# A change to a kernel

A Trainium2 kernel in raw Bass. Each change is traced through the code before it is run; then its result is given, and at the end why.

## The inputs

From the reference program:

~~~python
kernel_name = 'mk_xattn_ffn_d1_seqx_r4_dc12c7'
~~~

The reference program's inputs, by name, type and shape:

~~~text
x: float32 [16, 256, 512]
ctx_2048: float32 [16, 256, 512]
L0_xattn_Wq: float32 [512, 2048]
L0_xattn_Wk: float32 [512, 2048]
L0_xattn_Wv: float32 [512, 2048]
L0_xattn_Wo: float32 [2048, 512]
L0_ffn_w_gate: float32 [2048, 512]
L0_ffn_w_up: float32 [2048, 512]
L0_ffn_w_down: float32 [512, 2048]
~~~

## The kernel

This version passes the check below. Parts that the changes do not touch are left out, as marked.

~~~python
import numpy as np
import concourse.bass as bass
from concourse import mybir
from contextlib import ExitStack
F32 = mybir.dt.float32
F16 = mybir.dt.float16
BF16 = mybir.dt.bfloat16
FP8 = mybir.dt.float8e4
I32 = mybir.dt.int32
ALU = mybir.AluOpType
ACT = mybir.ActivationFunctionType
AX_X = mybir.AxisListType.X
P = 128
B, S, D, H, HD, I = 16, 256, 512, 16, 128, 2048
BLOCK = 32
NBLK = D // BLOCK
KC = D // P
QUAD = 4
NQ = B * H // QUAD
QPB = H // QUAD
ROWS = S // QPB
TILES = B * S // P
CHUNKS = I // 512
FFN_TILES = 48
FFN_FROM, FFN_TO = QPB, QPB + FFN_TILES
WCHUNK = 8192
OFF_V = QUAD * 2 * KC * P
OFF_O = OFF_V + 2 * KC * 256
PIECE = 1024
PIECES = WCHUNK // PIECE
X_SCALE, W_SCALE, V_SCALE, P_SCALE, C_SCALE = 8.0, 128.0, 8.0, 4096.0, 16.0
QK_OUT = HD ** -0.25 / (X_SCALE * W_SCALE)
V_OUT = V_SCALE / (X_SCALE * W_SCALE)
C_OUT = C_SCALE / (P_SCALE * V_SCALE)
O_OUT = 1.0 / (C_SCALE * W_SCALE)
EXP_MASK = 0x7F800000
TINY = 2.0 ** -100
PARTS = ((0, 0), (0, 1), (1, 0))
def build(nc, xq, kvt, wattn, wffn, xtok, out):
    x1s = nc.dram_tensor("x1_scratch", (B, 2, P, D), F32, kind="Internal").ap()
    wqs = nc.dram_tensor("ffn_scratch", (FFN_TILES, P, 4 * P), BF16, kind="Internal").ap()
    ctx = ExitStack()
    with ctx:
        def sb(name, cols, dt, rows=P):
            return ctx.enter_context(nc.sbuf_tensor(name, [rows, cols], dt))
        def bank(name):
            return ctx.enter_context(nc.psum_tensor(name, [P, 512], F32))
        def sem(name):
            return ctx.enter_context(nc.semaphore(name))
# ... lines 50 to 97 left out
        def carve(cols, dt=F32):
            at = places[0]
            places[0] += cols * mybir.dt.size(dt) // 4
            assert places[0] <= 2 * WCHUNK
            t = space[:, at:places[0]]
            return t if dt == F32 else t.bitcast(dt)
        xres = carve(D)
        sil = carve(2 * 512)
        inter = carve(4 * 512)
        iq = carve(4 * 512, BF16)
        iqT = carve(2 * 512, BF16)
        i8 = carve(2 * 512, FP8)
        i_amax, i_pow, i_inv, i_scale = carve(32), carve(32), carve(32), carve(32, BF16)
        FW = 2 * 2 * WCHUNK
        fw = wall[:, FW:FW + FFN_TILES * 512].bitcast(BF16)
        bS, bQK, bC, bV, bPT, bO, bX, bW = [bank(n) for n in
                                            ("b_s", "b_qk", "b_c", "b_v", "b_pt", "b_o", "b_x", "b_w")]
# ... lines 115 to 120 left out
        names = """waited ident_ready zeroed first_x_loaded first_kv_loaded
# ... lines 122 to 125 left out
            qk_done qk_hi qk_lo c_done c_hi c_lo v_done v_hi v_lo pt_done pt_hi pt_lo o_done o_added
            acc_loaded x1_stored
            ffn_loaded ffn_amax ffn_pow ffn_scale ffn_inv ffn_y ffn_exp ffn_magic ffn_add ffn_sub ffn_clip ffn_q
            ffn_tr ffn_moved ffn_stored ffn_resident
            tile_loaded res_loaded t_sum t_mean t_square t_step t_rstd t_xn
            x_amax_done x_pow_done x_scale_done x_inv_done x_round x_clip x_q t_tr t_moved
            gu_done silu_done inner_done i_amax_done i_pow_done i_inv_done i_round i_clip i_q
            i_tr i_moved d_done out_ready out_stored"""
        sm = {n: sem(n) for n in names.split()}
        sm["first_loaded"] = [sem(f"first_loaded{pc}") for pc in range(PIECES)]
        block = ctx.enter_context(nc.Block())
        def wait_apart(eng, name, value):
            eng.wait_ge(sm[name], value)
            eng.sem_inc(sm["waited"], 1)
        def par_tile(buf, n):
            return buf[:, bass.ds((n & 4) * 512, 2048)].rearrange("p (t c h f) -> p t c h f", t=2, c=KC, h=2)
        def prep_slot(buf, m, part):
            v = buf[:, :].rearrange("p (u c h z f) -> p u z h c f", u=4, c=KC, h=2, z=2)
            return v[:, bass.ds((m >> 1) & 3, 1), bass.ds(m & 1, 1), part, :, :].rearrange("p u z c f -> p (u z c) f")
        def attn_w(n, part, off, size):
            return wall[:, bass.ds((n & 3) * (2 * WCHUNK) + part * WCHUNK + off, size)]
# ... lines 147 to 152 left out
        def first_slot(buf, tile_, part):
            return buf[:, tile_ * 1024:(tile_ + 1) * 1024].rearrange("p (c h f) -> p h c f", c=KC, h=2)[:, part]
        def first_kv(m):
            return first_kv_rows[:, m * KC * ROWS:(m + 1) * KC * ROWS].rearrange("p (c f) -> p c f", c=KC)
        def half(buf, part, size=512):
            return buf[:, part * size:(part + 1) * size]
        def by_block(t):
            return t.rearrange("p (e b) -> p b e", b=NBLK)
# ... lines 161 to 165 left out
        def _(eng):
# ... lines 167 to 196 left out
            def load_tile(dst, t, done):
                eng.wait_ge(sm["x1_stored"], 16 * ((t >> 1) + 1))
                eng.dma_start(dst, x1s.rearrange("b t p d -> (b t) p d")[bass.ds(t, 1), :, :]
                              .rearrange("g p f -> p (g f)")).then_inc(done, 16)
            load_tile(xt, 0, sm["tile_loaded"])
            def load_resident(w0, w1, quads):
                eng.wait_ge(sm["v_done"], 4 * quads)
                eng.wait_ge(sm["o_done"], 4 * quads)
                eng.dma_start(fw[:, w0 * 512:w1 * 512].rearrange("p (w f) -> p w f", w=w1 - w0),
                              wqs[w0:w1].rearrange("w p f -> p w f")).then_inc(sm["ffn_resident"], 16)
            load_resident(0, 32, NQ - 1)
            eng.wait_ge(sm["ffn_resident"], 16)
            eng.wait_ge(sm["t_xn"], 1)
            load_tile(xt, 1, sm["tile_loaded"])
            load_resident(32, FFN_TILES, NQ)
            eng.wait_ge(sm["o_done"], 4 * NQ + 4)
            load_tile(xres, 0, sm["res_loaded"])
            eng.wait_ge(sm["t_xn"], 2)
# ... lines 215 to 227 left out
                load_tile(xres, t + 1, sm["res_loaded"])
# ... lines 229 to 236 left out
        def _(eng):
# ... lines 238 to 247 left out
            def load_x(r):
                eng.dma_start(xrow[:, :], xq[bass.ds((r + QPB) & (NQ - 1), 1), :, :].rearrange("g p f -> p (g f)")
                              ).then_inc(sm["x_loaded"], 16)
            def load_kv(r):
                eng.dma_start(kvrow[:, :], kvt[bass.ds((r + QPB) & (NQ - 1), 1), :, :].rearrange("g p f -> p (g f)")
                              ).then_inc(sm["kv_loaded"], 16)
            def rstd(rows, width, aggr, step, done, m):
                def then(ins, k):
                    ins.then_inc(sm[step], 1)
                    wait_apart(eng, step, 5 * m + k)
                wait_apart(eng, aggr, m + 1)
                r = [rs[0:rows, width * a:width * (a + 1)] for a in range(6)]
                var = mv[0:rows, 1:2 * width:2]
                half_, eps = [powers[0:rows, a:a + 1].to_broadcast([rows, width]) for a in range(2)]
                then(eng.tensor_tensor(r[1], var, eps, ALU.add), 1)
                then(eng.tensor_tensor(r[2], r[1], half_, ALU.pow), 2)
                then(eng.tensor_tensor(r[3], r[2], r[2], ALU.mult), 3)
                then(eng.tensor_tensor(r[4], r[3], r[1], ALU.mult), 4)
                then(eng.tensor_scalar(r[5], r[4], -0.5, 1.5, ALU.mult, ALU.add), 5)
                eng.tensor_tensor(r[0], r[2], r[5], ALU.mult).then_inc(sm[done], 1)
# ... lines 268 to 283 left out
            def mean(t):
                wait_apart(eng, "t_sum", t + 1)
                eng.tensor_scalar(ts[:, 1:2], ts[:, 0:1], -1.0 / D, 0.0, ALU.mult, ALU.add).then_inc(sm["t_mean"], 1)
# ... lines 287 to 302 left out
            def x_rescale(t):
                wait_apart(eng, "x_clip", t + 1)
                eng.tensor_tensor(grid(xq_b), grid(xq_b), spread(x_scale), ALU.mult).then_inc(sm["x_q"], 1)
            def batch(s, ffn=False, more=True, prepare=True):
                for q in range(QPB):
                    n = 4 * s + q
                    if prepare:
                        prep(n)
                    if ffn:
                        round_ffn(n - FFN_FROM)
                    if q == 0:
                        slot = acc[:, bass.ds((s & 1) * 2 * D, 2 * D)].rearrange("p (t d) -> p t d", t=2)
                        if not isinstance(s, int) or s > 0:
                            wait_apart(eng, "o_added", 16 * s + 4)
                            eng.dma_start(x1s[bass.ds(s - 1, 1), :, :, :].rearrange("b t p d -> p (b t) d"), slot
                                          ).then_inc(sm["x1_stored"], 16)
                            wait_apart(eng, "x1_stored", 16 * s)
                        if more:
                            eng.dma_start(slot, xtok[bass.ds(s + 1, 1), :, :, :].rearrange("b t p d -> p (b t) d")
                                          ).then_inc(sm["acc_loaded"], 16)
            load_x(0)
            load_kv(0)
            slot1 = acc[:, 2 * D:4 * D].rearrange("p (t d) -> p t d", t=2)
            eng.dma_start(slot1, xtok[0].rearrange("t p d -> p t d")).then_inc(sm["acc_loaded"], 16)
            rstd(P, 2, "first_aggr", "first_step", "first_rstd", 0)
            batch(0)
            batch(1, ffn=True)
            with eng.Fori(2, 13) as s:
# ... lines 331 to 341 left out
            eng.dma_start(x1s[B - 1].rearrange("t p d -> p t d"),
                          acc[:, 0:2 * D].rearrange("p (t d) -> p t d", t=2)).then_inc(sm["x1_stored"], 16)
            eng.wait_ge(sm["x1_stored"], 16 * B)
            def tile(t, ahead=True, more=True):
                if ahead:
                    mean(t + 2)
                if more:
                    x_round(t + 1)
                if ahead:
                    tile_rstd(t + 2)
                if more:
                    x_rescale(t + 1)
            with eng.Fori(0, TILES - 2) as t:
                tile(t)
            tile(TILES - 2, ahead=False)
        @block.scalar
        def _(eng):
            def hi(dst, src, scale, ready, value, done):
                eng.wait_ge(sm[ready], value)
                eng.activation(dst, src, ACT.Copy, scale=scale).then_inc(sm[done], 1)
            def split_piece(chunk, pc):
                if isinstance(chunk, int) and chunk == 0:
                    eng.wait_ge(sm["first_loaded"][pc], 16)
                else:
                    eng.wait_ge(sm[f"stage_loaded{pc % 2}"], 16 * ((chunk - 1) * (PIECES // 2) + pc // 2 + 1))
                eng.activation(piece(chunk, pc, 0), staged(chunk, pc), ACT.Copy,
                               scale=W_SCALE).then_inc(sm["piece_hi"], 1)
# ... lines 369 to 374 left out
            def quad(n, front=True, split=False, ffn=False, prepare=True):
                for k in range(QUAD):
                    i = 4 * n + k
                    if front or k == 0:
                        eng.wait_ge(sm["max_done"], i + 1)
                        eng.wait_ge(sm["pt_done"], i)
                        for q in range(2):
                            last = eng.activation(half(prob, q, 256), half(bS, q, 256), ACT.Exp,
                                                  bias=nmax[:, q:q + 1], scale=1.0, accum_out=rsum[:, q:q + 1])
                        last.then_inc(sm["exp_done"], 1)
                    if front:
                        hi(half(qk, 0), bQK[:, :], QK_OUT, "qk_done", i + 1, "qk_hi")
                    if front or k < 2:
                        hi(half(cbuf, 2 * ((k + 2) % 4), 256), bC[:, 0:256], C_OUT, "c_done", i + 1, "c_hi")
                    if front:
                        hi(half(vbuf, 2 * k, 256), bV[:, 0:256], V_OUT, "v_done", i + 1, "v_hi")
                    if prepare and k == 1:
                        x_prep(n)
                    if prepare and k == 2:
                        kv_prep(n)
                    if ffn and k == 0:
                        w = n - FFN_FROM - 1
                        eng.wait_ge(sm["ffn_tr"], w + 1)
                        if not isinstance(w, int) or w > 0:
                            eng.wait_ge(sm["ffn_stored"], 16 * w)
                        eng.activation(wt[:, :], pW, ACT.Copy).then_inc(sm["ffn_moved"], 1)
                    if front or k == 0:
                        hi(half(probT, 0), bPT[:, :], 1.0, "pt_done", i + 1, "pt_hi")
                    if split:
                        split_piece(n + 1, 2 * k)
                        split_piece(n + 1, 2 * k + 1)
            def tile_sum(t):
                eng.wait_ge(sm["tile_loaded"], 16 * (t + 1))
                eng.activation(xdump, xt, ACT.Identity, accum_out=ts[:, 0:1]).then_inc(sm["t_sum"], 1)
            def tile_square(t):
                eng.wait_ge(sm["t_mean"], t + 1)
                eng.activation(xdump, xt, ACT.Square, bias=ts[:, 1:2], accum_out=ts[:, 2:3]
                               ).then_inc(sm["t_square"], 1)
            def tile_apply(t):
                eng.wait_ge(sm["t_rstd"], t + 1)
                if not isinstance(t, int) or t > 0:
                    eng.wait_ge(sm["x_round"], t)
                eng.activation(xn, xt, ACT.Identity, bias=ts[:, 4:5], scale=ts[:, 3:4]).then_inc(sm["t_xn"], 1)
            eng.preload_act_table(ACT.Exp)
            for pc in range(2):
                split_piece(0, pc)
            for m in range(QPB):
                hi(prep_slot(kvT, m, 0), first_kv(m), X_SCALE, "first_kv_loaded", 16, "first_kv_hi")
            for pc in range(2, 4):
                split_piece(0, pc)
            for tile_ in range(2):
                hi(first_slot(xT, tile_, 0), first_bank[tile_][:, :].rearrange("p (c f) -> p c f", c=KC), X_SCALE,
                   "first_tr", tile_ + 1, "first_hi")
            for pc in range(4, PIECES):
                split_piece(0, pc)
            quad(0, split=True)
            with eng.Fori(1, 3) as n:
                quad(n, split=True)
            quad(3)
# ... lines 434 to 442 left out
            tile_square(0)
            quad(NQ - 2, prepare=False)
            tile_apply(0)
            tile_sum(1)
            quad(NQ - 1, prepare=False)
            tile_square(1)
            quad(NQ, front=False, prepare=False)
            eng.preload_act_table(ACT.Silu)
            def move_x(t):
                eng.wait_ge(sm["t_tr"], t + 1)
                eng.activation(xqT, pX, ACT.Copy).then_inc(sm["t_moved"], 1)
            def move_inner(c, k):
                eng.wait_ge(sm["i_tr"], c + 1)
                eng.activation(half(iqT, k % 2), pI[k % 2], ACT.Copy).then_inc(sm["i_moved"], 1)
            def tile(t, front=True, back=True, ahead=True, more=True):
                for k in range(CHUNKS):
                    u = 4 * t + k
                    if front:
                        eng.wait_ge(sm["gu_done"], u + 1)
                        eng.activation(half(sil, k % 2), gate[k % 2][:, :], ACT.Silu).then_inc(sm["silu_done"], 1)
                    if more and k == 3:
                        move_x(t + 1)
                    if back:
                        move_inner(u - 4, k)
                    if ahead and k == 0:
                        tile_sum(t + 2)
                    if ahead and k == 1:
                        tile_square(t + 2)
                    if ahead and k == 3:
                        tile_apply(t + 2)
            move_x(0)
            tile_apply(1)
            tile(0, back=False)
            with eng.Fori(1, TILES - 2) as t:
                tile(t)
            tile(TILES - 2, ahead=False)
            tile(TILES - 1, ahead=False, more=False)
            tile(TILES, front=False, ahead=False, more=False)
        @block.vector
        def _(eng):
            eng.wait_ge(sm["ident_ready"], 6)
            def lo(dst, src, hi_part, scale, ready, value, done):
                eng.wait_ge(sm[ready], value)
                eng.scalar_tensor_tensor(out=dst, in0=src, scalar=scale, in1=hi_part,
                                         op0=ALU.mult, op1=ALU.subtract).then_inc(sm[done], 1)
            def split_piece(chunk, pc):
                g = chunk * PIECES + pc
                lo(piece(chunk, pc, 1), staged(chunk, pc), piece(chunk, pc, 0),
                   W_SCALE, "piece_hi", g + 1, "piece_lo")
# ... lines 492 to 496 left out
            def apply(dst, src, rows, tile_=0):
                return eng.tensor_scalar(dst, src, mv[0:rows, 2 * tile_:2 * tile_ + 1], rs[0:rows, tile_:tile_ + 1],
                                         ALU.subtract, ALU.mult)
# ... lines 500 to 536 left out
            def quad(n, front=True, split=False, ffn=False, prepare=True):
                w = n - FFN_FROM
                for k in range(QUAD):
                    i = 4 * n + k
                    if front or k == 0:
                        eng.wait_ge(sm["s_done"], i + 1)
                        eng.tensor_reduce(nmax[:, :], bS[:, :].rearrange("p (q f) -> p q f", q=2), AX_X, ALU.max,
                                          negate=True).then_inc(sm["max_done"], 1)
                    if prepare and k == 0:
                        x_stats(n)
                    if prepare and k == 1:
                        x_apply(n)
                    if ffn and k == 0:
                        ffn_scales(w)
                    if front or k == 0:
                        eng.wait_ge(sm["exp_done"], i + 1)
                        eng.reciprocal(rrec[:, :], rsum[:, :]).then_inc(sm["rec_done"], 1)
                        eng.wait_ge(sm["rec_done"], i + 1)
                        for q in range(2):
                            last = eng.tensor_scalar(half(prob, q, 256), half(prob, q, 256), rrec[:, q:q + 1], P_SCALE,
                                                     ALU.mult, ALU.mult)
                        last.then_inc(sm["norm_done"], 1)
                    if front:
                        lo(half(qk, 1), bQK[:, :], half(qk, 0), QK_OUT, "qk_hi", i + 1, "qk_lo")
                    if ffn and k == 1:
                        ffn_y(w)
                    if front or k < 2:
                        s = 2 * ((k + 2) % 4)
                        lo(half(cbuf, s + 1, 256), bC[:, 0:256], half(cbuf, s, 256), C_OUT, "c_hi", i + 1, "c_lo")
                    if front:
                        lo(half(vbuf, 2 * k + 1, 256), bV[:, 0:256], half(vbuf, 2 * k, 256), V_OUT,
                           "v_hi", i + 1, "v_lo")
                    if prepare and k == 1:
                        x_lo(n)
                    if prepare and k == 2:
                        kv_lo(n)
                    if front or k == 0:
                        lo(half(probT, 1), bPT[:, :], half(probT, 0), 1.0, "pt_hi", i + 1, "pt_lo")
                    if isinstance(n, int) and n == 0:
                        eng.sem_inc(sm["o_added"], 1)
                    else:
                        eng.wait_ge(sm["o_done"], i + 1)
                        eng.wait_ge(sm["o_added"], i)
                        if k == 0:
                            eng.wait_ge(sm["acc_loaded"], 16 * (((n - 1) >> 2) + 1))
                        a = acc[:, bass.ds((((n + 3) >> 2) & 1) * (2 * D) + (k % 2) * D, D)]
                        eng.scalar_tensor_tensor(out=a, in0=bO[:, :], scalar=O_OUT, in1=a, op0=ALU.mult, op1=ALU.add
                                                 ).then_inc(sm["o_added"], 1)
                    if split:
                        split_piece(n + 1, 2 * k)
                        split_piece(n + 1, 2 * k + 1)
            def powers_of(amax, pw, ready, m, done):
                eng.wait_ge(sm[ready], m + 1)
                eng.tensor_scalar(pw.bitcast(I32), amax.bitcast(I32), EXP_MASK, None, ALU.bitwise_and
                                  ).then_inc(sm[done], 1)
# ... lines 592 to 595 left out
            def scale_of(pw, scale):
                return eng.tensor_scalar(scale, pw, 16.0, None, ALU.mult)
# ... lines 598 to 603 left out
            def x_inverse(t):
                inverse_of(x_pow, x_inv, "x_pow_done", t, "x_inv_done")
                scale_of(x_pow, x_scale).then_inc(sm["x_scale_done"], 1)
# ... lines 607 to 617 left out
            for tile_ in range(2):
                last = eng.bn_aggr(mv[:, 2 * tile_:2 * tile_ + 2], stat[:, 6 * tile_:6 * tile_ + 6])
            last.then_inc(sm["first_aggr"], 1)
            for pc in range(2):
                split_piece(0, pc)
            eng.wait_ge(sm["first_rstd"], 1)
            for tile_ in range(2):
                apply(half(first_norm, tile_), half(first_x, tile_), P, tile_).then_inc(sm["first_xn"], 1)
            for m in range(QPB):
                lo(prep_slot(kvT, m, 1), first_kv(m), prep_slot(kvT, m, 0), X_SCALE,
                   "first_kv_hi", m + 1, "first_lo")
            for pc in range(2, 4):
                split_piece(0, pc)
            for tile_ in range(2):
                lo(first_slot(xT, tile_, 1), first_bank[tile_][:, :].rearrange("p (c f) -> p c f", c=KC),
                   first_slot(xT, tile_, 0), X_SCALE, "first_hi", tile_ + 1, "first_lo")
            for pc in range(4, PIECES):
                split_piece(0, pc)
            quad(0, split=True)
            with eng.Fori(1, 3) as n:
                quad(n, split=True)
            quad(3)
# ... lines 640 to 660 left out
            def i_reduce(v, v2):
                eng.wait_ge(sm["inner_done"], 2 * v + 2)
                eng.tensor_reduce(i_amax, pair_of(inter, v2).rearrange("p (c e b) -> p c b e", c=2, b=NBLK), AX_X,
                                  ALU.max, apply_absolute_value=True).then_inc(sm["i_amax_done"], 1)
            def i_round(v, v2):
                wait_apart(eng, "i_inv_done", v + 1)
                eng.tensor_tensor(pair_tile(i8), pair_tile(pair_of(inter, v2)), pair_spread(i_inv), ALU.mult,
                                  saturate=False).then_inc(sm["i_round"], 1)
            def i_clip(v, v2):
                eng.wait_ge(sm["i_round"], v + 1)
                if not isinstance(v, int) or v >= 2:
                    wait_apart(eng, "i_tr", 2 * v - 2)
                elif v < 2:
                    eng.sem_inc(sm["waited"], 1)
                eng.tensor_scalar(pair_of(iq, v2), i8, 7.5 / 64, -7.5 / 64, ALU.min, ALU.max).then_inc(sm["i_clip"], 1)
            def i_rescale(v, v2):
                eng.wait_ge(sm["i_clip"], v + 1)
                eng.tensor_tensor(pair_tile(pair_of(iq, v2)), pair_tile(pair_of(iq, v2)), pair_spread(i_scale),
                                  ALU.mult).then_inc(sm["i_q"], 1)
            def inner(t, k):
                eng.wait_ge(sm["silu_done"], 4 * t + k + 1)
                eng.tensor_tensor(half(inter, k), up[k % 2][:, :], half(sil, k % 2), ALU.mult
                                  ).then_inc(sm["inner_done"], 1)
            def final(t):
                eng.wait_ge(sm["d_done"], t + 1)
                eng.wait_ge(sm["res_loaded"], 16 * (t + 1))
                eng.tensor_tensor(xres, bO[:, :], xres, ALU.add).then_inc(sm["out_ready"], 1)
            def tile(t, front=True, before=True, out=True, more=True):
                b, a = 2 * t - 1, 2 * t
                if front:
                    inner(t, 0)
                if more:
                    x_reduce(t + 1)
                if out:
                    final(t - 2)
                if before:
                    i_round(b, 1)
                if more:
                    x_power(t + 1)
                if front:
                    inner(t, 1)
                if before:
                    i_clip(b, 1)
                if more:
                    x_inverse(t + 1)
                if front:
                    i_reduce(a, 0)
                if before:
                    i_rescale(b, 1)
                if not front:
                    return
                powers_of(i_amax, i_pow, "i_amax_done", a, "i_pow_done")
                inner(t, 2)
                inverse_of(i_pow, i_inv, "i_pow_done", a, "i_inv_done")
                scale_of(i_pow, i_scale)
                if more:
                    x_clip(t + 1)
                i_round(a, 0)
                inner(t, 3)
                i_clip(a, 0)
                i_reduce(a + 1, 1)
                i_rescale(a, 0)
                powers_of(i_amax, i_pow, "i_amax_done", a + 1, "i_pow_done")
                inverse_of(i_pow, i_inv, "i_pow_done", a + 1, "i_inv_done")
                scale_of(i_pow, i_scale)
            tile(0, before=False, out=False)
            tile(1, out=False)
            with eng.Fori(2, TILES - 1) as t:
                tile(t)
            tile(TILES - 1, more=False)
            tile(TILES, front=False, more=False)
            final(TILES - 1)
        @block.tensor
        def _(eng):
            eng.wait_ge(sm["ident_ready"], 6)
            eng.wait_ge(sm["zeroed"], 3)
            def product(out, pairs):
                for a, (l, r) in enumerate(pairs):
                    last = eng.matmul(out, l, r, start=(a == 0), stop=(a == len(pairs) - 1))
                return last
# ... lines 741 to 744 left out
                    last = eng.transpose(bX[:, c * ROWS:(c + 1) * ROWS], xnorm[:, c * P:(c + 1) * P],
                                         ident[0:ROWS, 0:ROWS])
                last.then_inc(sm["x_tr"], 1)
            def quad(n, front=True, ffn=False, prepare=True):
                xb, kb = par_tile(xT, n), par_tile(kvT, n)
                for k in range(QUAD):
                    i = 4 * n + k
# ... lines 752 to 756 left out
                                (qk[:, a * 512 + q * P:a * 512 + (q + 1) * P], qk[:, b * 512 + 256:b * 512 + 512])
                                for a, b in PARTS])
                        last.then_inc(sm["s_done"], 1)
                    if isinstance(n, int) and n == 0:
                        eng.wait_ge(sm["piece_lo"], k + 1)
                    if front:
                        for which, src in ((0, xb), (1, kb)):
                            last = product(half(bQK, which, 256).rearrange("p (t f) -> p t f", t=2), [
                                (attn_w(n, a, ((k * 2 + which) * KC + c) * P, P), src[:, :, c, b, :])
                                for c in range(KC) for a, b in PARTS])
                        last.then_inc(sm["qk_done"], 1)
                    if front or k < 2:
# ... lines 769 to 774 left out
                             probT[:, b * 512 + kt * 256:b * 512 + (kt + 1) * 256])
                            for kt in range(2) for a, b in PARTS])
                        last.then_inc(sm["c_done"], 1)
                    if isinstance(n, int) and n == 0:
                        eng.wait_ge(sm["piece_lo"], 5 + k // 2)
                    if front:
                        last = product(bV[:, 0:256], [
                            (kb[:, k % 2, c, a, :], attn_w(n, b, OFF_V + ((k // 2) * KC + c) * 256, 256))
                            for c in range(KC) for a, b in PARTS])
                        last.then_inc(sm["v_done"], 1)
                    if prepare and k == 1:
# ... lines 786 to 802 left out
                        eng.sem_inc(sm["o_done"], 1)
                        continue
                    eng.wait_ge(sm["o_added"], i)
                    if not front:
                        eng.wait_ge(sm["c_lo"], min(i, 4 * NQ + 2))
                    last = product(bO[:, :], [
                        (cbuf[:, (s * 2 + a) * 256 + (k % 2) * P:(s * 2 + a) * 256 + (k % 2 + 1) * P],
                         attn_w(n, b, OFF_O + s * 512, 512))
                        for s in (2 * (k // 2), 2 * (k // 2) + 1) for a, b in PARTS])
                    last.then_inc(sm["o_done"], 1)
            for tile_ in range(2):
                eng.wait_ge(sm["first_xn"], tile_ + 1)
                for c in range(KC):
                    last = eng.transpose(first_bank[tile_][:, c * P:(c + 1) * P],
                                         first_norm[:, tile_ * D + c * P:tile_ * D + (c + 1) * P], ident[:, :])
                last.then_inc(sm["first_tr"], 1)
            def ready(n, chunks):
                eng.wait_ge(sm["x_lo"], n)
                eng.wait_ge(sm["kv_lo"], n)
                eng.wait_ge(sm["piece_lo"], chunks * PIECES)
            eng.wait_ge(sm["first_lo"], QPB + 2)
            quad(0)
            with eng.Fori(1, 3) as n:
                ready(n, n + 1)
                quad(n)
            ready(3, QPB)
            quad(3)
            ready(FFN_FROM, QPB)
            quad(FFN_FROM)
            ready(FFN_FROM + 1, QPB)
            quad(FFN_FROM + 1, ffn=True)
            with eng.Fori(FFN_FROM + 2, FFN_TO + 1) as n:
                ready(n, QPB)
                quad(n, ffn=True)
            with eng.Fori(FFN_TO + 1, NQ - 4) as n:
                ready(n, QPB)
                quad(n)
            with eng.Fori(NQ - 4, NQ) as n:
                quad(n, prepare=False)
# ... lines 842 to 849 left out
            def ffn_rhs(tile0, c):
                return (fw[:, tile0 * 512:(tile0 + 4) * 512]
                        .rearrange("p (r c f) -> p r c f", r=4, c=4)[:, :, c, :])
# ... lines 853 to 871 left out
            def down(t, k):
                eng.wait_ge(sm["i_moved"], 4 * t + k + 1)
                if k == 0 and (not isinstance(t, int) or t > 0):
                    eng.wait_ge(sm["out_ready"], t)
                for c in range(4):
                    last = eng.matmul(bO[:, :], iqT[:, (k % 2) * 512 + c * P:(k % 2) * 512 + (c + 1) * P],
                                      ffn_rhs(32 + 4 * k, c), start=(k == 0 and c == 0), stop=(k == 3 and c == 3))
                if k == 3:
                    last.then_inc(sm["d_done"], 1)
            def tile(t, front=True, back=True, older=True, more=True):
                for k in range(CHUNKS):
                    if front:
                        gate_up(t, k)
                    if more and k == 3:
                        tile_transpose(t + 1)
                    if back:
                        inner_transpose(t - 1, k)
                    if k == 0 and older:
                        down(t - 2, 3)
                    if k > 0 and back:
                        down(t - 1, k - 1)
            tile_transpose(0)
            eng.wait_ge(sm["ffn_resident"], 32)
            tile(0, back=False, older=False)
            tile(1, older=False)
            with eng.Fori(2, TILES - 1) as t:
                tile(t)
            tile(TILES - 1, more=False)
            tile(TILES, front=False, more=False)
            down(TILES - 1, 3)
def kernel(x, ctx_2048, L0_xattn_Wq, L0_xattn_Wk, L0_xattn_Wv, L0_xattn_Wo,
# ... lines 903 to 905 left out
    def interleave(a, axis):
        s = a.shape
        a = a.reshape(s[:axis] + (s[axis] // D, NBLK, BLOCK) + s[axis + 1:])
        return np.swapaxes(a, axis + 1, axis + 2).reshape(s)
# ... lines 910 to 914 left out
    qkw = np.stack([wq, wk]).reshape(2, KC, P, QPB, QUAD, HD).transpose(3, 2, 4, 0, 1, 5)
    vw = np.asarray(L0_xattn_Wv).reshape(KC, P, QPB, 2, 256).transpose(2, 1, 3, 0, 4)
    ow = np.roll(interleave(np.asarray(L0_xattn_Wo), 1).reshape(QPB, QUAD, HD, D), 1, axis=0).transpose(0, 2, 1, 3)
    wattn = np.concatenate([a.reshape(QPB, P, -1) for a in (qkw, vw, ow)], axis=2)
    wattn = wattn.reshape(QPB, P, PIECES, PIECE).transpose(0, 2, 1, 3).reshape(QPB * PIECES, P, PIECE)
    rows = [interleave(interleave(np.asarray(w), 0), 1).reshape(16, P, D) for w in (L0_ffn_w_gate, L0_ffn_w_up)]
    down = interleave(interleave(np.asarray(L0_ffn_w_down), 0), 1)
    down = down.reshape(KC, P, CHUNKS, 512).transpose(2, 0, 1, 3).reshape(16, P, 512)
# ... lines 923 to 927 left out
    for name, a in arrays.items():
        arrays[name] = a = np.ascontiguousarray(a)
        args.append(nc.dram_tensor(name, a.shape, mybir.dt.from_np(a.dtype), kind="ExternalInput").ap())
    out = nc.dram_tensor("out", (TILES, P, D), F32, kind="ExternalOutput").ap()
# ... lines 932 to 936 left out
~~~

## The check

Each version is built for the chip and then run in the instruction-level simulator with its race detector on. The run must end, and the outputs must be finite and agree with the reference within bounds. A version can fail by a data race, a semaphore race, a deadlock, NaN or inf, wrong values, a read of memory that it has not written, or a refusal by the build. The simulator fills memory that was never written with NaN and refuses most reads of bytes that still belong to an earlier tile.

## Change 1, to the kernel above

~~~diff
--- before.py
+++ after.py
@@ -24,10 +24,10 @@
 FFN_TILES = 48
 FFN_FROM, FFN_TO = QPB, QPB + FFN_TILES
 WCHUNK = 8192
-OFF_V = QUAD * 2 * KC * P
-OFF_O = OFF_V + 2 * KC * 256
 PIECE = 1024
 PIECES = WCHUNK // PIECE
+EARLY = 4
+QK_AT, V_AT, O_AT = (0, 3, 4, 7), (1, 5), (2, 6)
 X_SCALE, W_SCALE, V_SCALE, P_SCALE, C_SCALE = 8.0, 128.0, 8.0, 4096.0, 16.0
 QK_OUT = HD ** -0.25 / (X_SCALE * W_SCALE)
 V_OUT = V_SCALE / (X_SCALE * W_SCALE)
@@ -102,6 +102,7 @@
             t = space[:, at:places[0]]
             return t if dt == F32 else t.bitcast(dt)
         xres = carve(D)
+        dsum = carve(D)
         sil = carve(2 * 512)
         inter = carve(4 * 512)
         iq = carve(4 * 512, BF16)
@@ -126,11 +127,11 @@
             qk_done qk_hi qk_lo c_done c_hi c_lo v_done v_hi v_lo pt_done pt_hi pt_lo o_done o_added
             acc_loaded x1_stored
             ffn_loaded ffn_amax ffn_pow ffn_scale ffn_inv ffn_y ffn_exp ffn_magic ffn_add ffn_sub ffn_clip ffn_q
-            ffn_tr ffn_moved ffn_stored ffn_resident
+            ffn_tr ffn_moved ffn_stored gate_up_resident down_resident
             tile_loaded res_loaded t_sum t_mean t_square t_step t_rstd t_xn
             x_amax_done x_pow_done x_scale_done x_inv_done x_round x_clip x_q t_tr t_moved
             gu_done silu_done inner_done i_amax_done i_pow_done i_inv_done i_round i_clip i_q
-            i_tr i_moved d_done out_ready out_stored"""
+            i_tr i_moved d_done d_moved out_ready out_stored"""
         sm = {n: sem(n) for n in names.split()}
         sm["first_loaded"] = [sem(f"first_loaded{pc}") for pc in range(PIECES)]
         block = ctx.enter_context(nc.Block())
@@ -199,16 +200,15 @@
                 eng.dma_start(dst, x1s.rearrange("b t p d -> (b t) p d")[bass.ds(t, 1), :, :]
                               .rearrange("g p f -> p (g f)")).then_inc(done, 16)
             load_tile(xt, 0, sm["tile_loaded"])
-            def load_resident(w0, w1, quads):
+            def load_resident(w0, w1, quads, done):
                 eng.wait_ge(sm["v_done"], 4 * quads)
                 eng.wait_ge(sm["o_done"], 4 * quads)
                 eng.dma_start(fw[:, w0 * 512:w1 * 512].rearrange("p (w f) -> p w f", w=w1 - w0),
-                              wqs[w0:w1].rearrange("w p f -> p w f")).then_inc(sm["ffn_resident"], 16)
-            load_resident(0, 32, NQ - 1)
-            eng.wait_ge(sm["ffn_resident"], 16)
+                              wqs[w0:w1].rearrange("w p f -> p w f")).then_inc(sm[done], 16)
             eng.wait_ge(sm["t_xn"], 1)
             load_tile(xt, 1, sm["tile_loaded"])
-            load_resident(32, FFN_TILES, NQ)
+            load_resident(0, 32, NQ - 1, "gate_up_resident")
+            load_resident(32, FFN_TILES, NQ, "down_resident")
             eng.wait_ge(sm["o_done"], 4 * NQ + 4)
             load_tile(xres, 0, sm["res_loaded"])
             eng.wait_ge(sm["t_xn"], 2)
@@ -320,11 +320,11 @@
                         if more:
                             eng.dma_start(slot, xtok[bass.ds(s + 1, 1), :, :, :].rearrange("b t p d -> p (b t) d")
                                           ).then_inc(sm["acc_loaded"], 16)
+            rstd(P, 2, "first_aggr", "first_step", "first_rstd", 0)
             load_x(0)
             load_kv(0)
             slot1 = acc[:, 2 * D:4 * D].rearrange("p (t d) -> p t d", t=2)
             eng.dma_start(slot1, xtok[0].rearrange("t p d -> p t d")).then_inc(sm["acc_loaded"], 16)
-            rstd(P, 2, "first_aggr", "first_step", "first_rstd", 0)
             batch(0)
             batch(1, ffn=True)
             with eng.Fori(2, 13) as s:
@@ -342,18 +342,29 @@
             eng.dma_start(x1s[B - 1].rearrange("t p d -> p t d"),
                           acc[:, 0:2 * D].rearrange("p (t d) -> p t d", t=2)).then_inc(sm["x1_stored"], 16)
             eng.wait_ge(sm["x1_stored"], 16 * B)
-            def tile(t, ahead=True, more=True):
+            def final(t):
+                eng.wait_ge(sm["res_loaded"], 16 * (t + 1))
+                wait_apart(eng, "d_moved", t + 1)
+                eng.tensor_tensor(xres, dsum, xres, ALU.add).then_inc(sm["out_ready"], 1)
+            def tile(t, out=True, ahead=True, more=True):
                 if ahead:
                     mean(t + 2)
+                if out:
+                    final(t - 2)
                 if more:
                     x_round(t + 1)
                 if ahead:
                     tile_rstd(t + 2)
                 if more:
                     x_rescale(t + 1)
-            with eng.Fori(0, TILES - 2) as t:
+            tile(0, out=False)
+            tile(1, out=False)
+            with eng.Fori(2, TILES - 2) as t:
                 tile(t)
             tile(TILES - 2, ahead=False)
+            tile(TILES - 1, ahead=False, more=False)
+            tile(TILES, ahead=False, more=False)
+            final(TILES - 1)
         @block.scalar
         def _(eng):
             def hi(dst, src, scale, ready, value, done):
@@ -400,6 +411,9 @@
                         eng.activation(wt[:, :], pW, ACT.Copy).then_inc(sm["ffn_moved"], 1)
                     if front or k == 0:
                         hi(half(probT, 0), bPT[:, :], 1.0, "pt_done", i + 1, "pt_hi")
+                    if isinstance(n, int) and n == 0:
+                        for pc in range(EARLY + 2 * k, min(EARLY + 2 * k + 2, PIECES)):
+                            split_piece(0, pc)
                     if split:
                         split_piece(n + 1, 2 * k)
                         split_piece(n + 1, 2 * k + 1)
@@ -416,16 +430,14 @@
                     eng.wait_ge(sm["x_round"], t)
                 eng.activation(xn, xt, ACT.Identity, bias=ts[:, 4:5], scale=ts[:, 3:4]).then_inc(sm["t_xn"], 1)
             eng.preload_act_table(ACT.Exp)
-            for pc in range(2):
-                split_piece(0, pc)
+            split_piece(0, 0)
             for m in range(QPB):
                 hi(prep_slot(kvT, m, 0), first_kv(m), X_SCALE, "first_kv_loaded", 16, "first_kv_hi")
-            for pc in range(2, 4):
-                split_piece(0, pc)
+            split_piece(0, 1)
             for tile_ in range(2):
                 hi(first_slot(xT, tile_, 0), first_bank[tile_][:, :].rearrange("p (c f) -> p c f", c=KC), X_SCALE,
                    "first_tr", tile_ + 1, "first_hi")
-            for pc in range(4, PIECES):
+            for pc in range(2, EARLY):
                 split_piece(0, pc)
             quad(0, split=True)
             with eng.Fori(1, 3) as n:
@@ -443,23 +455,32 @@
             tile_square(0)
             quad(NQ - 2, prepare=False)
             tile_apply(0)
+            quad(NQ - 1, prepare=False)
             tile_sum(1)
-            quad(NQ - 1, prepare=False)
-            tile_square(1)
             quad(NQ, front=False, prepare=False)
             eng.preload_act_table(ACT.Silu)
+            tile_square(1)
             def move_x(t):
                 eng.wait_ge(sm["t_tr"], t + 1)
                 eng.activation(xqT, pX, ACT.Copy).then_inc(sm["t_moved"], 1)
             def move_inner(c, k):
                 eng.wait_ge(sm["i_tr"], c + 1)
                 eng.activation(half(iqT, k % 2), pI[k % 2], ACT.Copy).then_inc(sm["i_moved"], 1)
-            def tile(t, front=True, back=True, ahead=True, more=True):
+            def move_down(t):
+                eng.wait_ge(sm["d_done"], t + 1)
+                if not isinstance(t, int) or t > 0:
+                    eng.wait_ge(sm["out_ready"], t)
+                eng.activation(dsum, bO[:, :], ACT.Copy).then_inc(sm["d_moved"], 1)
+            def tile(t, front=True, back=True, out=True, ahead=True, more=True):
                 for k in range(CHUNKS):
                     u = 4 * t + k
+                    if out and k == 1:
+                        move_down(t - 2)
                     if front:
                         eng.wait_ge(sm["gu_done"], u + 1)
                         eng.activation(half(sil, k % 2), gate[k % 2][:, :], ACT.Silu).then_inc(sm["silu_done"], 1)
+                    if isinstance(t, int) and t == 0 and k == 0:
+                        tile_apply(1)
                     if more and k == 3:
                         move_x(t + 1)
                     if back:
@@ -471,13 +492,14 @@
                     if ahead and k == 3:
                         tile_apply(t + 2)
             move_x(0)
-            tile_apply(1)
-            tile(0, back=False)
-            with eng.Fori(1, TILES - 2) as t:
+            tile(0, back=False, out=False)
+            tile(1, out=False)
+            with eng.Fori(2, TILES - 2) as t:
                 tile(t)
             tile(TILES - 2, ahead=False)
             tile(TILES - 1, ahead=False, more=False)
             tile(TILES, front=False, ahead=False, more=False)
+            move_down(TILES - 1)
         @block.vector
         def _(eng):
             eng.wait_ge(sm["ident_ready"], 6)
@@ -582,6 +604,9 @@
                         a = acc[:, bass.ds((((n + 3) >> 2) & 1) * (2 * D) + (k % 2) * D, D)]
                         eng.scalar_tensor_tensor(out=a, in0=bO[:, :], scalar=O_OUT, in1=a, op0=ALU.mult, op1=ALU.add
                                                  ).then_inc(sm["o_added"], 1)
+                    if isinstance(n, int) and n == 0:
+                        for pc in range(EARLY + 2 * k, min(EARLY + 2 * k + 2, PIECES)):
+                            split_piece(0, pc)
                     if split:
                         split_piece(n + 1, 2 * k)
                         split_piece(n + 1, 2 * k + 1)
@@ -618,20 +643,18 @@
             for tile_ in range(2):
                 last = eng.bn_aggr(mv[:, 2 * tile_:2 * tile_ + 2], stat[:, 6 * tile_:6 * tile_ + 6])
             last.then_inc(sm["first_aggr"], 1)
-            for pc in range(2):
-                split_piece(0, pc)
+            split_piece(0, 0)
             eng.wait_ge(sm["first_rstd"], 1)
             for tile_ in range(2):
                 apply(half(first_norm, tile_), half(first_x, tile_), P, tile_).then_inc(sm["first_xn"], 1)
             for m in range(QPB):
                 lo(prep_slot(kvT, m, 1), first_kv(m), prep_slot(kvT, m, 0), X_SCALE,
                    "first_kv_hi", m + 1, "first_lo")
-            for pc in range(2, 4):
-                split_piece(0, pc)
+            split_piece(0, 1)
             for tile_ in range(2):
                 lo(first_slot(xT, tile_, 1), first_bank[tile_][:, :].rearrange("p (c f) -> p c f", c=KC),
                    first_slot(xT, tile_, 0), X_SCALE, "first_hi", tile_ + 1, "first_lo")
-            for pc in range(4, PIECES):
+            for pc in range(2, EARLY):
                 split_piece(0, pc)
             quad(0, split=True)
             with eng.Fori(1, 3) as n:
@@ -681,18 +704,12 @@
                 eng.wait_ge(sm["silu_done"], 4 * t + k + 1)
                 eng.tensor_tensor(half(inter, k), up[k % 2][:, :], half(sil, k % 2), ALU.mult
                                   ).then_inc(sm["inner_done"], 1)
-            def final(t):
-                eng.wait_ge(sm["d_done"], t + 1)
-                eng.wait_ge(sm["res_loaded"], 16 * (t + 1))
-                eng.tensor_tensor(xres, bO[:, :], xres, ALU.add).then_inc(sm["out_ready"], 1)
-            def tile(t, front=True, before=True, out=True, more=True):
+            def tile(t, front=True, before=True, more=True):
                 b, a = 2 * t - 1, 2 * t
                 if front:
                     inner(t, 0)
                 if more:
                     x_reduce(t + 1)
-                if out:
-                    final(t - 2)
                 if before:
                     i_round(b, 1)
                 if more:
@@ -703,10 +720,10 @@
                     i_clip(b, 1)
                 if more:
                     x_inverse(t + 1)
+                if before:
+                    i_rescale(b, 1)
                 if front:
                     i_reduce(a, 0)
-                if before:
-                    i_rescale(b, 1)
                 if not front:
                     return
                 powers_of(i_amax, i_pow, "i_amax_done", a, "i_pow_done")
@@ -718,18 +735,16 @@
                 i_round(a, 0)
                 inner(t, 3)
                 i_clip(a, 0)
+                i_rescale(a, 0)
                 i_reduce(a + 1, 1)
-                i_rescale(a, 0)
                 powers_of(i_amax, i_pow, "i_amax_done", a + 1, "i_pow_done")
                 inverse_of(i_pow, i_inv, "i_pow_done", a + 1, "i_inv_done")
                 scale_of(i_pow, i_scale)
-            tile(0, before=False, out=False)
-            tile(1, out=False)
-            with eng.Fori(2, TILES - 1) as t:
+            tile(0, before=False)
+            with eng.Fori(1, TILES - 1) as t:
                 tile(t)
             tile(TILES - 1, more=False)
             tile(TILES, front=False, more=False)
-            final(TILES - 1)
         @block.tensor
         def _(eng):
             eng.wait_ge(sm["ident_ready"], 6)
@@ -745,7 +760,7 @@
                     last = eng.transpose(bX[:, c * ROWS:(c + 1) * ROWS], xnorm[:, c * P:(c + 1) * P],
                                          ident[0:ROWS, 0:ROWS])
                 last.then_inc(sm["x_tr"], 1)
-            def quad(n, front=True, ffn=False, prepare=True):
+            def quad(n, front=True, fresh=False, ffn=False, prepare=True):
                 xb, kb = par_tile(xT, n), par_tile(kvT, n)
                 for k in range(QUAD):
                     i = 4 * n + k
@@ -757,12 +772,12 @@
                                 (qk[:, a * 512 + q * P:a * 512 + (q + 1) * P], qk[:, b * 512 + 256:b * 512 + 512])
                                 for a, b in PARTS])
                         last.then_inc(sm["s_done"], 1)
-                    if isinstance(n, int) and n == 0:
-                        eng.wait_ge(sm["piece_lo"], k + 1)
+                    if fresh:
+                        eng.wait_ge(sm["piece_lo"], n * PIECES + QK_AT[k] + 1)
                     if front:
                         for which, src in ((0, xb), (1, kb)):
                             last = product(half(bQK, which, 256).rearrange("p (t f) -> p t f", t=2), [
-                                (attn_w(n, a, ((k * 2 + which) * KC + c) * P, P), src[:, :, c, b, :])
+                                (attn_w(n, a, QK_AT[k] * PIECE + (which * KC + c) * P, P), src[:, :, c, b, :])
                                 for c in range(KC) for a, b in PARTS])
                         last.then_inc(sm["qk_done"], 1)
                     if front or k < 2:
@@ -775,11 +790,11 @@
                              probT[:, b * 512 + kt * 256:b * 512 + (kt + 1) * 256])
                             for kt in range(2) for a, b in PARTS])
                         last.then_inc(sm["c_done"], 1)
-                    if isinstance(n, int) and n == 0:
-                        eng.wait_ge(sm["piece_lo"], 5 + k // 2)
+                    if fresh and k % 2 == 0:
+                        eng.wait_ge(sm["piece_lo"], n * PIECES + V_AT[k // 2] + 1)
                     if front:
                         last = product(bV[:, 0:256], [
-                            (kb[:, k % 2, c, a, :], attn_w(n, b, OFF_V + ((k // 2) * KC + c) * 256, 256))
+                            (kb[:, k % 2, c, a, :], attn_w(n, b, V_AT[k // 2] * PIECE + c * 256, 256))
                             for c in range(KC) for a, b in PARTS])
                         last.then_inc(sm["v_done"], 1)
                     if prepare and k == 1:
@@ -803,11 +818,13 @@
                         eng.sem_inc(sm["o_done"], 1)
                         continue
                     eng.wait_ge(sm["o_added"], i)
+                    if fresh and k % 2 == 0:
+                        eng.wait_ge(sm["piece_lo"], n * PIECES + O_AT[k // 2] + 1)
                     if not front:
                         eng.wait_ge(sm["c_lo"], min(i, 4 * NQ + 2))
                     last = product(bO[:, :], [
                         (cbuf[:, (s * 2 + a) * 256 + (k % 2) * P:(s * 2 + a) * 256 + (k % 2 + 1) * P],
-                         attn_w(n, b, OFF_O + s * 512, 512))
+                         attn_w(n, b, O_AT[s // 2] * PIECE + (s % 2) * 512, 512))
                         for s in (2 * (k // 2), 2 * (k // 2) + 1) for a, b in PARTS])
                     last.then_inc(sm["o_done"], 1)
             for tile_ in range(2):
@@ -816,26 +833,23 @@
                     last = eng.transpose(first_bank[tile_][:, c * P:(c + 1) * P],
                                          first_norm[:, tile_ * D + c * P:tile_ * D + (c + 1) * P], ident[:, :])
                 last.then_inc(sm["first_tr"], 1)
-            def ready(n, chunks):
+            def ready(n):
                 eng.wait_ge(sm["x_lo"], n)
                 eng.wait_ge(sm["kv_lo"], n)
-                eng.wait_ge(sm["piece_lo"], chunks * PIECES)
             eng.wait_ge(sm["first_lo"], QPB + 2)
-            quad(0)
-            with eng.Fori(1, 3) as n:
-                ready(n, n + 1)
-                quad(n)
-            ready(3, QPB)
-            quad(3)
-            ready(FFN_FROM, QPB)
+            quad(0, fresh=True)
+            with eng.Fori(1, QPB) as n:
+                ready(n)
+                quad(n, fresh=True)
+            ready(FFN_FROM)
             quad(FFN_FROM)
-            ready(FFN_FROM + 1, QPB)
+            ready(FFN_FROM + 1)
             quad(FFN_FROM + 1, ffn=True)
             with eng.Fori(FFN_FROM + 2, FFN_TO + 1) as n:
-                ready(n, QPB)
+                ready(n)
                 quad(n, ffn=True)
             with eng.Fori(FFN_TO + 1, NQ - 4) as n:
-                ready(n, QPB)
+                ready(n)
                 quad(n)
             with eng.Fori(NQ - 4, NQ) as n:
                 quad(n, prepare=False)
@@ -872,7 +886,7 @@
             def down(t, k):
                 eng.wait_ge(sm["i_moved"], 4 * t + k + 1)
                 if k == 0 and (not isinstance(t, int) or t > 0):
-                    eng.wait_ge(sm["out_ready"], t)
+                    eng.wait_ge(sm["d_moved"], t)
                 for c in range(4):
                     last = eng.matmul(bO[:, :], iqT[:, (k % 2) * 512 + c * P:(k % 2) * 512 + (c + 1) * P],
                                       ffn_rhs(32 + 4 * k, c), start=(k == 0 and c == 0), stop=(k == 3 and c == 3))
@@ -891,8 +905,9 @@
                     if k > 0 and back:
                         down(t - 1, k - 1)
             tile_transpose(0)
-            eng.wait_ge(sm["ffn_resident"], 32)
+            eng.wait_ge(sm["gate_up_resident"], 16)
             tile(0, back=False, older=False)
+            eng.wait_ge(sm["down_resident"], 16)
             tile(1, older=False)
             with eng.Fori(2, TILES - 1) as t:
                 tile(t)
@@ -915,8 +930,10 @@
     qkw = np.stack([wq, wk]).reshape(2, KC, P, QPB, QUAD, HD).transpose(3, 2, 4, 0, 1, 5)
     vw = np.asarray(L0_xattn_Wv).reshape(KC, P, QPB, 2, 256).transpose(2, 1, 3, 0, 4)
     ow = np.roll(interleave(np.asarray(L0_xattn_Wo), 1).reshape(QPB, QUAD, HD, D), 1, axis=0).transpose(0, 2, 1, 3)
-    wattn = np.concatenate([a.reshape(QPB, P, -1) for a in (qkw, vw, ow)], axis=2)
-    wattn = wattn.reshape(QPB, P, PIECES, PIECE).transpose(0, 2, 1, 3).reshape(QPB * PIECES, P, PIECE)
+    wattn = np.empty((QPB, PIECES, P, PIECE), qkw.dtype)
+    for at, a in ((QK_AT, qkw), (V_AT, vw), (O_AT, ow)):
+        wattn[:, list(at)] = a.reshape(QPB, P, len(at), PIECE).transpose(0, 2, 1, 3)
+    wattn = wattn.reshape(QPB * PIECES, P, PIECE)
     rows = [interleave(interleave(np.asarray(w), 0), 1).reshape(16, P, D) for w in (L0_ffn_w_gate, L0_ffn_w_up)]
     down = interleave(interleave(np.asarray(L0_ffn_w_down), 0), 1)
     down = down.reshape(KC, P, CHUNKS, 512).transpose(2, 0, 1, 3).reshape(16, P, 512)
~~~

### Trace

1. The diff in order.
- Constants: `OFF_V`/`OFF_O` go; `EARLY = 4`, `QK_AT`, `V_AT`, `O_AT` place the weight pieces.
- `dsum = carve(D)`; semaphores `gate_up_resident`, `down_resident`, `d_moved`.
- Sync: `load_tile(xt, 1, ...)` precedes both `load_resident` calls, each with its own semaphore.
- GpSimd: `rstd` precedes `load_x(0)`; `final` moves here, reading `dsum` and `xres`; the tile loop is peeled.
- Scalar: chunk 0 pieces 4 to 7 move into `quad(0)`; `tile_sum(1)`, `tile_square(1)`, `tile_apply(1)` move later; `move_down` copies `bO` to `dsum`.
- Vector: the same piece move; `final` goes; `i_rescale` goes ahead of `i_reduce`; the loop starts at 1.
- Tensor: `fresh` waits on `piece_lo`, new weight offsets, `down` waits on `d_moved`, split resident waits.
- Host: `wattn` is packed by the three tuples.

2. Weight layout. `qkw` gives 4 pieces per chunk, `vw` 2, `ow` 2; the tuples cover 0 to 7 once each. For k=1, QK sits at `QK_AT[1] * PIECE` = 3072 with `(which * KC + c) * P` running up to 896+128 = 1024. V has `c * 256` up to 1024, O has `(s % 2) * 512` up to 1024. Host and device agree.

3. Resident loads. `fw` starts at column 32768 of `wall`, which is the slot of n & 3 = 2. Entries 0 to 31 fill 16384 columns, just that slot; its last quad is 62, and `4 * quads` = 252 on `v_done` and `o_done` covers it. Entries 32 to 47 lie in slot 3, and 256 covers quad 63. Gate and up use entries below 32 so far as printed; `gate_up` is partly left out. `down` uses `32 + 4 * k`, and `down_resident` is waited on before `tile(1)`, where `down(0, 0)` first occurs. Closed by those waits.

4. Is `final` legal and ordered on GpSimd? Its operands `dsum` and `xres` come from `carve`, not PSUM; the Trainium skill's PSUM page says GpSimd cannot access PSUM, and `bO` is now read by ScalarE. `dsum` is written after `d_done` t+1, read after `d_moved` t+1, and rewritten only after `out_ready` t. `down(t, 0)` overwrites `bO` only after `d_moved` t. TILES = 32: `move_down` runs 0 to 27 in the loop (t = 2 to 29), then 28, 29, 30 and 31; `final` covers the same numbers. At t=32, `down(30, 3)` at k=0 gives `d_done` 31, `move_down(30)` gives `d_moved` 31, and `down(31, 0)` goes on. No cycle there.

5. The order of `i_rescale`. It waits for `i_clip` v+1, and `scale_of` was issued earlier on VectorE, ahead of that clip. The next `scale_of` comes behind the wait of `powers_of` for `i_amax_done`, which `i_reduce` raises after `i_rescale`, so `i_scale` is not replaced early. In the first loop trip t=1, `i_clip(1, 1)` waits for `i_tr` at 2·1−2 = 0, which is met at once.

6. The pieces of chunk 0. Question: do the counters still name the pieces they are meant to? VectorE's `split_piece` has `g = chunk * PIECES + pc` and waits on `"piece_hi", g + 1`. ScalarE adds one to `piece_hi` per piece, in the order it issues them. Before the change all 8 pieces of chunk 0 came before `quad(0, split=True)`, so the count equalled g+1.

7. ScalarE's new order by hand. Before `quad(0)`: pieces 0, 1, then `range(2, EARLY)` = 2, 3, so `piece_hi` = 4. In `quad(0)`, k=0: `range(EARLY + 2 * k, min(EARLY + 2 * k + 2, PIECES))` = 4, 5, giving 6. Then `if split:` runs chunk 1 pieces 0 and 1, giving 8. Pieces 6 and 7 of chunk 0 come only at the end of k=1 and would be increments 9 and 10.

8. VectorE's order. Chunk 0 pieces 0 to 3 wait for 1 to 4. At the end of k=0 pieces 4 and 5 wait for 5 and 6, which are met, so `piece_lo` reaches 6. Next `split_piece(n + 1, 2 * k)` is chunk 1 piece 0: g = 8, so the wait is `piece_hi` ≥ 9. ScalarE's k=0 ends at 8.

9. Can ScalarE reach its ninth increment without VectorE? Its k=1 begins with `eng.wait_ge(sm["max_done"], i + 1)`, that is `max_done` ≥ 2. The increment to 2 is VectorE's `tensor_reduce` at the head of its own k=1, behind the wait for 9. VectorE has given only one `max_done`. ScalarE is the only printed producer of `piece_hi`; the lines left out after its `split_piece` are not guessed at. The two queues are in order, so neither gets past: a cycle between `piece_hi` 9 and `max_done` 2.

10. Does a wrong value or race come before that? TensorE's `piece_lo` waits are 1 and 2 at k=0 and 4 at k=1; those counts still mean chunk 0's leading pieces, because VectorE's first 6 are chunk 0 in order. Its first ambiguous wait is 8 at k=3 (two of the eight counts would be chunk 1 pieces). VectorE's piece 6 would wait for 7, a count reached by chunk 1 piece 0, and could read an unwritten high half. Both lie beyond the stop: `piece_lo` stays at 6 and VectorE never reaches k=1.

11. The remaining places. `fresh` for n = 1 to 3 waits at `n * PIECES + ...` and depends on the same counters, after the stall. The later `tile_apply(1)` comes after `gu_done` 1, which the printed lines tie to `move_x(0)` ahead of it; no second cycle shows.

12. Weighing. The miscounts at TensorE's k=3 and at VectorE's piece 6 are real but unreachable. The stall in `quad(0)`, k=0, is met first and does not depend on timing: VectorE waits for a ninth `piece_hi`, ScalarE has made eight and waits for a second `max_done`. The forecast is a deadlock early in the run.

Verdict before the run: it deadlocks (chance of passing: 3 in 100).

### Result

The version deadlocked.

~~~text
DeadlockException: Deadlock detected!
simulate(): machine quiescent with 8 timeline(s) still parked — deadlock:
  Core 0: DVE waits for ACT, ACT waits for DVE.
  The program has branches, so an instruction said to be still to come may never run.
  Core 0: DVE is stuck at I-2228 (TensorScalarPtr, kernel.py:508): piece_hi (Sem116) is 8 and must be >= 9. ACT I-1236 (Activation, kernel.py:378) would add 1, but comes 8 instructions after I-1222, where ACT is stuck; 15 more instructions would add to it.
  Core 0: ACT is stuck at I-1222 (EventSemaphore, just before kernel.py:393): max_done (Sem131) is 1 and must be >= 2. DVE I-2232 (TensorReduce, kernel.py:565) would add 1, but comes 2 instructions after I-2228, where DVE is stuck; 39 more instructions would add to it.
  Core 0: PE is stuck at I-3766 (EventSemaphore, just before kernel.py:760): xn_ready (Sem124) is 0 and must be >= 1. DVE I-2235 (TensorScalarPtr, kernel.py:520) would add 1, but comes 4 instructions after I-2228, where DVE is stuck; 5 more instructions would add to it.
  Core 0: PL is stuck at I-253 (EventSemaphore, just before kernel.py:249): xn_ready (Sem124) is 0 and must be >= 1. DVE I-2235 (TensorScalarPtr, kernel.py:520) would add 1, but comes 4 instructions after I-2228, where DVE is stuck; 5 more instructions would add to it.
  Core 0: SP is stuck at I-8599 (FusedRegOps, just before kernel.py:169): piece_lo (Sem117) is 6 and must be >= 9. DVE I-2228 (TensorScalarPtr, kernel.py:508) would add 1, but DVE is stuck at it; 17 more i
~~~

## Trying a fix

Steps 7 to 9 found it: DVE needs `piece_hi` 9 with 8 made, ACT needs `max_done` 2 with 1 made. Chunk 1 overtakes pieces 6 and 7 of chunk 0. Both queues must finish chunk 0 at k=0, before `if split:`, which restores `g + 1` and TensorE's `piece_lo` counts.

~~~diff
--- before.py
+++ after.py
@@ -412,6 +412,6 @@
                     if front or k == 0:
                         hi(half(probT, 0), bPT[:, :], 1.0, "pt_done", i + 1, "pt_hi")
-                    if isinstance(n, int) and n == 0:
-                        for pc in range(EARLY + 2 * k, min(EARLY + 2 * k + 2, PIECES)):
+                    if isinstance(n, int) and n == 0 and k == 0:
+                        for pc in range(EARLY, PIECES):
                             split_piece(0, pc)
                     if split:
@@ -605,6 +605,6 @@
                         eng.scalar_tensor_tensor(out=a, in0=bO[:, :], scalar=O_OUT, in1=a, op0=ALU.mult, op1=ALU.add
                                                  ).then_inc(sm["o_added"], 1)
-                    if isinstance(n, int) and n == 0:
-                        for pc in range(EARLY + 2 * k, min(EARLY + 2 * k + 2, PIECES)):
+                    if isinstance(n, int) and n == 0 and k == 0:
+                        for pc in range(EARLY, PIECES):
                             split_piece(0, pc)
                     if split:
~~~

At the end of k=0 both engines take pieces 4 to 7, then chunk 1 pieces 0 and 1. ScalarE reaches `piece_hi` 10 before it needs `max_done` 2, so VectorE's wait for 9 is met and every count again names its piece. The staging places of chunk 0 are left out; one reused during `quad(0)` could now race. Faults in the moved `final` or in the resident loads may also have been hidden. Passing still looks likelier than not. Chance of passing: 77 in 100.

The patched version passed the check.

The pass confirms that chunk order in both queues removes the deadlock and that no hidden fault shows in the simulator; it was not run on a chip. The patch cures the fault. "Both queues must finish chunk 0 at k=0" is too strong: holding back chunk 1's pieces until chunk 0's are issued would also keep g in order. Given up is the spread of pieces 4 to 7, two per k; k=0 now carries six pieces.

## Why change 1 failed

`piece_hi` is a running count, and VectorE's `split_piece` takes it as an index: `g = chunk * PIECES + pc`, then a wait for `g + 1`. From the code, every count names the piece its waiter means if both engines issue pieces in the order of g. Before the change, all of chunk 0 stood ahead of `quad(0, split=True)`. A chip would hang likewise (not run): the Trainium skill's hang page lists an unsatisfiable set of semaphore waits as a cause.

The trace in hindsight. Steps 6 to 9 decided it, and their final counts hold. One clause of step 10 is false: VectorE's piece 6 could not read an unwritten high half. Chunk 1 piece 1 stands ahead of it on the same queue and waits for `piece_hi` 10, a count that already includes ScalarE's pieces 6 and 7. The low wait of 7 is a miscount, but it would have been harmless. The miscount at TensorE's wait for 8 was real but never reached; the patched version has neither, since g runs in order. Step 9 did not guess at the lines left out after ScalarE's `split_piece`; the message's stuck points settle that they give no ninth increment before k=1. Step 3 on `gate_up` and step 11's claim about `gu_done` rest partly on left-out lines. The failing run never reached them, and the patched version leaves those lines of change 1 as they were, so its simulator pass supports both there.

To carry over. When pieces guarded by one running semaphore count are moved into another loop, list the producer's issue order, including work that the loop already issues. Check that every consumer's wait can be met, and that this wait, or one before it in the same queue, covers the increment of the piece it needs.
